# A change to a kernel

A Trainium2 kernel in Tile for eight cores. Each change is traced through the code before it is run; then its result is given, and at the end why.

## The inputs

From the reference program:

~~~python
kernel_name = 'mk_xattn_ffn_d1_seqx_r8_48dec6'
~~~

The reference program's inputs, by name, type and shape, before any split over the cores:

~~~text
x: bfloat16 [64, 64, 128]
ctx_1024: bfloat16 [64, 64, 128]
L0_xattn_Wq: bfloat16 [128, 128]
L0_xattn_bq: bfloat16 [128]
L0_xattn_Wk: bfloat16 [128, 128]
L0_xattn_bk: bfloat16 [128]
L0_xattn_Wv: bfloat16 [128, 128]
L0_xattn_bv: bfloat16 [128]
L0_xattn_Wo: bfloat16 [128, 128]
L0_xattn_bo: bfloat16 [128]
L0_ffn_gate_w: bfloat16 [8, 128]
L0_ffn_w1: bfloat16 [8, 128, 448]
L0_ffn_w2: bfloat16 [8, 448, 128]
L0_ffn_w3: bfloat16 [8, 128, 448]
~~~

## The kernel

This version passes the check below.

~~~python
import ml_dtypes
import numpy as np
import concourse.bass as bass
import concourse.tile as tile
from concourse import mybir
from concourse.libnrt import (
    PhysicalAddress,
    get_dma_mask_from_physical,
    logical_to_physical_core_id,
)
BF = mybir.dt.bfloat16
F32 = mybir.dt.float32
ALU = mybir.AluOpType
ACTF = mybir.ActivationFunctionType
AX = mybir.AxisListType
ENG = mybir.EngineType
NP = 4
EPS = 1e-5
CAP = 20
SCALE = float(1.0 / np.sqrt(8.0))
def input_shard_spec():
    eight = ("core_a", "core_b", "hbm")
    return {"x": (eight, None, None), "ctx_1024": (eight, None, None)}
def _constants():
    i = np.arange(128)
    ident = np.eye(128, dtype=np.float32)
    tri = ((i[:, None] // 64 == i[None, :] // 64) & (i[:, None] <= i[None, :])).astype(np.float32)
    qmask = ((i[:, None] // 8) % 8 == np.arange(8)[None, :]).astype(np.float32)
    slot = np.arange(40)
    mine = slot[None, :] // CAP == i[:, None] // 64
    code = np.where(mine, slot[None, :] % CAP + 1, -1).astype(np.float32)
    codes = np.repeat(code[:, :, None], 8, axis=2).reshape(128, 320)
    first = np.concatenate([ident, -ident, qmask], axis=1).astype(ml_dtypes.bfloat16)
    third = np.concatenate([tri, codes], axis=1).astype(ml_dtypes.bfloat16)
    return first, third
def kernel(tc, ins, outs):
    nc = tc.nc
    out = outs[0]
    V, S, G, T = nc.vector, nc.scalar, nc.gpsimd, nc.tensor
    first, third = _constants()
    c1_dram = nc.inline_tensor(first, name="consts_a")
    c3_dram = nc.inline_tensor(third, name="consts_b")
    with (
        tc.sbuf_pool(name="keep", bufs=1) as keep,
        tc.sbuf_pool(name="work", bufs=2) as work,
        tc.psum_pool(name="ps", bufs=1) as ps,
    ):
        turn = {}
        def bank(kind, shape, dt=F32):
            ids = {"sc": (0, 1), "st": (2, 3, 4), "m": (5, 6)}.get(kind, (kind,))
            n = turn.get(kind, 0)
            turn[kind] = n + 1
            k = ids[n % len(ids)]
            return ps.tile(shape, dt, tag=f"bank{k}", name=f"bank{k}")
        x_sb = keep.tile([128, NP, 128], BF, name="x_sb")
        c_sb = keep.tile([128, 2, 2, 128], BF, name="c_sb")
        c1 = keep.tile([128, 264], BF, name="c1")
        c3 = keep.tile([128, 128 + 320], BF, name="c3")
        w_sb = keep.tile([128, 4, 128], BF, name="w_sb")
        bias = keep.tile([128, 3], BF, name="bias")
        bo = keep.tile([1, 128], BF, name="bo")
        gw = keep.tile([8, 128], BF, name="gw")
        w1 = keep.tile([128, 8, 512], BF, name="w1")
        w3 = keep.tile([128, 8, 512], BF, name="w3")
        w2 = keep.tile([128, 8, 4, 128], BF, name="w2")
        def tok(ap):
            return ap.rearrange("b s d -> (b s) d").rearrange("(p t) d -> t p d", t=128)
        def pairs(ap):
            return ap.rearrange("b s d -> (b s) d").rearrange("(h m y) d -> m h y d", m=128, y=2)
        xv, cv = tok(ins["x"]), pairs(ins["ctx_1024"])
        nc.sync.dma_start(out=c1[:], in_=c1_dram[:, :])
        nc.scalar.dma_start(out=c_sb[:], in_=cv)
        nc.sync.dma_start(out=w_sb[:, 1, :], in_=ins["L0_xattn_Wk"][:, :])
        nc.scalar.dma_start(out=x_sb[:, 0:1], in_=xv[:, 0:1])
        nc.sync.dma_start(out=bias[:, 1:2], in_=ins["L0_xattn_bk"][:].unsqueeze(1))
        nc.sync.dma_start(out=w_sb[:, 0, :], in_=ins["L0_xattn_Wq"][:, :])
        nc.sync.dma_start(out=bias[:, 0:1], in_=ins["L0_xattn_bq"][:].unsqueeze(1))
        nc.sync.dma_start(out=x_sb[:, 1:2], in_=xv[:, 1:2])
        nc.sync.dma_start(out=w_sb[:, 2, :], in_=ins["L0_xattn_Wv"][:, :])
        nc.sync.dma_start(out=x_sb[:, 2:4], in_=xv[:, 2:4])
        nc.sync.dma_start(out=w_sb[:, 3, :], in_=ins["L0_xattn_Wo"][:, :])
        nc.sync.dma_start(out=c3[:], in_=c3_dram[:, :])
        nc.sync.dma_start(out=bias[:, 2:3], in_=ins["L0_xattn_bv"][:].unsqueeze(1))
        nc.sync.dma_start(out=bo[:], in_=ins["L0_xattn_bo"][:].unsqueeze(0))
        nc.sync.dma_start(out=gw[:], in_=ins["L0_ffn_gate_w"][:, :])
        for h in range(2):
            e = slice(4 * h, 4 * h + 4)
            nc.sync.dma_start(out=w1[:, e, 0:448], in_=ins["L0_ffn_w1"][e].rearrange("e d f -> d e f"))
            nc.sync.dma_start(out=w3[:, e, 0:448], in_=ins["L0_ffn_w3"][e].rearrange("e d f -> d e f"))
            for q in range(4):
                nc.sync.dma_start(
                    out=w2[:, 4 * h + q, 0:3],
                    in_=ins["L0_ffn_w2"][4 * h + q, 0:384].rearrange("(c p) d -> p c d", p=128),
                )
            nc.sync.dma_start(
                out=w2[0:64, e, 3], in_=ins["L0_ffn_w2"][e, 384:448].rearrange("e p d -> p e d")
            )
        S.preload_act_table_set("natural_log_exp_and_others")
        ident = c1[:, 0:128]
        nident = c1[:, 128:256]
        qmask = c1[:, 256:264]
        tri = c3[:, 0:128]
        codes = c3[:, 128:448].rearrange("p (c e) -> p c e", e=8)
        warm = keep.tile([128, 512], BF, name="warm")
        eps = keep.tile([128, 1], F32, name="eps")
        vbd = keep.tile([128, 8, 8, 2, 9], BF, name="vbd")
        ones = keep.tile([128, 128], BF, name="ones")
        comb = keep.tile([128, NP, 8, 64], BF, name="comb")
        gbuf = [keep.tile([128, 2, 2, 64], BF, name=f"gbuf{k}") for k in range(6)]
        kmask = keep.tile([128, 8, 64], BF, name="kmask")
        x1f = keep.tile([128, NP, 128], F32, name="x1f")
        ebase = keep.tile([128, 16], F32, name="ebase")
        mhalf = keep.tile([128, 1], F32, name="mhalf")
        wT = keep.tile([128, 4, 128], BF, name="wT")
        cT = keep.tile([128, NP, 128], BF, name="cT")
        kT = keep.tile([128, NP, 128], BF, name="kT")
        kx = keep.tile([128, 8, 8, 64], BF, name="kx")
        qT = keep.tile([128, NP, 128], BF, name="qT")
        xT = keep.tile([128, NP, 128], BF, name="xT")
        xn = keep.tile([128, NP, 128], BF, name="xn")
        cb = keep.tile([128, 128], BF, name="cb")
        gT = keep.tile([128, 8], BF, name="gT")
        wqT, wkT, wvT, woT = (wT[:, n, :] for n in range(4))
        st1 = keep.tile([128, NP, 6], F32, name="st1")
        mv1 = keep.tile([128, NP, 2], F32, name="mv1")
        rs1 = keep.tile([128, NP], F32, name="rs1")
        x1 = keep.tile([128, NP, 128], BF, name="x1")
        xn2 = keep.tile([128, NP, 128], BF, name="xn2")
        lg = keep.tile([128, NP, 8], F32, name="lg")
        top = keep.tile([128, NP, 8], F32, name="top")
        sel = keep.tile([128, NP, 8], BF, name="sel")
        posk = keep.tile([128, NP, 8], BF, name="posk")
        disp = keep.tile([128, NP, 40, 8], BF, name="disp")
        xd = keep.tile([128, 2, 8, 2, 40], BF, name="xd")
        dl = keep.tile([128, NP, 8], F32, name="dl")
        ex = keep.tile([128, NP, 8], F32, name="ex")
        sm = keep.tile([128, NP], F32, name="sm")
        rsm = keep.tile([128, NP], F32, name="rsm")
        pr = keep.tile([128, NP, 8], BF, name="pr")
        cbT = keep.tile([128, 2, 8, 128], BF, name="cbT")
        ob = keep.tile([128, NP, 128], BF, name="ob")
        gath = keep.tile([128, 2, 8, 2, 128], BF, name="gath")
        def fills():
            V.memset(warm[:], 0.0)
            V.memset(eps[:], EPS)
            V.memset(mhalf[:], -0.5)
            V.memset(ebase[:], float(np.e))
            V.memset(vbd[:], 0.0)
            for j2 in range(2):
                V.memset(vbd[64 * j2 : 64 * j2 + 64, :, :, j2, 8:9], 1.0)
        def late_fills():
            G.memset(ones[:], 1.0)
            G.memset(cb[:], 0.0)
            for g in gbuf:
                G.memset(g[:], 0.0)
            G.memset(w1[:, :, 448:512], 0.0)
            G.memset(w3[:, :, 448:512], 0.0)
            G.memset(w2[64:128, :, 3], 0.0)
            G.memset(comb[:], 0.0)
        def keep_warm(n, cols=512):
            pz = bank(7, [128, 512])
            for k in range(n):
                T.matmul(pz[:, 0:cols], warm[:, 0:128], warm[:, 0:cols])
        def load_w(n):
            pw = bank("m", [128, 128], BF)
            T.transpose(pw[:], w_sb[:, n, :], ident)
            S.copy(wT[:, n], pw[:])
        def load_ctx(h, copy):
            pc = bank("m", [128, 2, 128], BF)
            for y in range(2):
                T.transpose(pc[:, y, :], c_sb[:, h, y, :], ident)
            copy(
                cT[:, 2 * h : 2 * h + 2].rearrange("d p (b y i) -> d (p b) y i", b=2, y=2),
                pc[:].rearrange("d y (b i) -> d b y i", b=4),
            )
        def keys(p0, p1):
            n = p1 - p0
            pk = bank("st", [128, n, 128])
            T.matmul(pk[:].rearrange("d p t -> d (p t)"), wkT, cT[:, p0:p1].rearrange("d p t -> d (p t)"))
            S.activation(kT[:, p0:p1], pk[:], ACTF.Identity, bias=bias[:, 1:2])
        def mask_keys(eng, p):
            return eng.tensor_tensor(
                kx[:, 2 * p : 2 * p + 2],
                kT[:, p].rearrange("d (b k) -> d b k", b=2).unsqueeze(2).broadcast_to([128, 2, 8, 64]),
                kmask[:].unsqueeze(1).broadcast_to([128, 2, 8, 64]),
                ALU.mult,
            )
        def stats1(p0, p1):
            for p in range(p0, p1):
                V.bn_stats(st1[:, p], x_sb[:, p, :])
                V.bn_aggr(mv1[:, p], st1[:, p])
            S.activation(rs1[:, p0:p1], mv1[:, p0:p1, 1], ACTF.Ln, bias=eps[:])
            S.activation(rs1[:, p0:p1], rs1[:, p0:p1], ACTF.Exp, scale=-0.5)
        def norm1(p):
            V.tensor_scalar(
                xn[:, p, :], x_sb[:, p, :], mv1[:, p, 0:1], rs1[:, p : p + 1], ALU.subtract, ALU.mult
            )
        def queries(p0, p1, kind="st"):
            n = p1 - p0
            px = bank("m", [128, n, 128], BF)
            for p in range(p0, p1):
                T.transpose(px[:, p - p0, :], xn[:, p, :], ident)
            S.copy(xT[:, p0:p1], px[:])
            pq = bank(kind, [128, n, 128])
            T.matmul(pq[:].rearrange("d p t -> d (p t)"), wqT, xT[:, p0:p1].rearrange("d p t -> d (p t)"))
            S.activation(qT[:, p0:p1], pq[:], ACTF.Identity, bias=bias[:, 0:1])
        def values():
            pv = bank("st", [128, 8, 8, 8])
            for b in range(8):
                cols = cT[:].rearrange("d p t -> d (p t)")[:, 64 * b : 64 * b + 64]
                for j2 in range(2):
                    T.matmul(
                        pv[64 * j2 : 64 * j2 + 64, b],
                        cols,
                        wvT.rearrange("d (h j e) -> d h j e", j=2, e=8)[:, :, j2],
                    )
            return pv
        def place_values(pv, b0, b1):
            for j2 in range(2):
                r = slice(64 * j2, 64 * j2 + 64)
                S.copy(vbd[r, b0:b1, :, j2, 0:8], pv[r, b0:b1])
        def out_bias():
            pcb = bank("m", [1, 128])
            T.matmul(pcb[:], bias[:, 2:3], woT)
            V.tensor_tensor(cb[0:1, :], pcb[:], bo[:], ALU.add)
            pg = bank("m", [128, 8], BF)
            T.transpose(pg[:], gw[:], ident[0:8, 0:8])
            V.tensor_copy(gT[:], pg[:])
        A = [dict() for p in range(NP)]
        def scores(p):
            a = A[p]
            a["sc"] = [bank("sc", [128, 8, 64]) for r in range(2)]
            for b2 in range(2):
                for r in range(2):
                    rows = slice(64 * r, 64 * r + 64)
                    T.matmul(
                        a["sc"][r][64 * b2 : 64 * b2 + 64],
                        qT[rows, p, 64 * b2 : 64 * b2 + 64],
                        kx[rows, 2 * p + b2].rearrange("d j k -> d (j k)"),
                    )
            a["mx"] = [work.tile([128, 8], BF, name=f"mx{r}", tag=f"mx{r}") for r in range(2)]
            a["pT"] = [work.tile([128, 4, 2, 64], BF, name=f"pT{r}", tag=f"pT{r}") for r in range(2)]
        def maxes(p, r):
            V.tensor_reduce(A[p]["mx"][r][:], A[p]["sc"][r][:], AX.X, ALU.max)
        def scores_t(p, spin=0):
            a = A[p]
            a["st"] = [bank("st", [128, 4, 2, 64]) for r in range(2)]
            for k in range(spin):
                T.matmul(a["st"][0][:].rearrange("k j b q -> k (j b q)"), warm[:, 0:128], warm[:])
            for jp in range(4):
                for b2 in range(2):
                    for r in range(2):
                        rows = slice(64 * r, 64 * r + 64)
                        T.matmul(
                            a["st"][r][:, jp, b2],
                            kx[rows, 2 * p + b2, 2 * jp : 2 * jp + 2].rearrange("d j k -> d (j k)"),
                            qT[rows, p, 64 * b2 : 64 * b2 + 64],
                            start=jp == 0 and b2 == 0,
                            stop=False,
                        )
        def less_max(p, r):
            a = A[p]
            for jp in range(4):
                for j2 in range(2):
                    h = 2 * jp + j2
                    T.matmul(
                        a["st"][r][64 * j2 : 64 * j2 + 64, jp],
                        a["mx"][r][:, h : h + 1].broadcast_to([128, 64]),
                        nident,
                        start=False,
                        stop=jp == 3,
                    )
        def expo(p, r):
            S.activation(A[p]["pT"][r][:], A[p]["st"][r][:], ACTF.Exp, scale=SCALE)
        def av(p, r):
            a = A[p]
            if r == 0:
                a["po"] = bank(7, [128, 8, 2, 9])
            for jp in range(4):
                for b2 in range(2):
                    T.matmul(
                        a["po"][64 * b2 : 64 * b2 + 64, 4 * r + jp],
                        a["pT"][r][:, jp, b2],
                        vbd[:, 2 * p + b2, 4 * r + jp].rearrange("k j d -> k (j d)"),
                    )
        def norm(p):
            a = A[p]
            rec = work.tile([128, 8, 2], F32, name="rec", tag="rec")
            V.reciprocal(rec[:], a["po"][:, :, :, 8])
            a["on"] = work.tile([128, 8, 2, 8], BF, name="on", tag="on")
            V.tensor_tensor(
                a["on"][:],
                a["po"][:, :, :, 0:8],
                rec[:].unsqueeze(3).broadcast_to([128, 8, 2, 8]),
                ALU.mult,
            )
        def turn_o(p, copy):
            a = A[p]
            pot = bank("m", [128, 128], BF)
            T.transpose(pot[:], a["on"][:].rearrange("q h j d -> q (h j d)"), ident)
            a["oT"] = work.tile([128, 128], BF, name="oT", tag="oT")
            copy(a["oT"][:], pot[:])
        def project(p, copy):
            py = bank("m", [128, 128])
            T.matmul(py[:], ident, x_sb[:, p, :], start=True, stop=False)
            T.matmul(py[:], ones[:], cb[:], start=False, stop=False)
            T.matmul(py[:], A[p]["oT"][:], woT, start=False, stop=True)
            copy(x1f[:, p, :], py[:])
            G.tensor_copy(x1[:, p, :], x1f[:, p, :])
        def stats2(p):
            a = A[p]
            st2 = work.tile([128, 6], F32, name="ln_st", tag="ln_st")
            a["mv"] = work.tile([128, 2], F32, name="ln_mv", tag="ln_mv")
            V.bn_stats(st2[:], x1f[:, p, :])
            V.bn_aggr(a["mv"][:], st2[:])
        def rstd2(p):
            a = A[p]
            a["rs"] = work.tile([128, 1], F32, name="ln_rs", tag="ln_rs")
            S.activation(a["rs"][:], a["mv"][:, 1:2], ACTF.Ln, bias=eps[:])
            S.activation(a["rs"][:], a["rs"][:], ACTF.Exp, scale=-0.5)
        def rstd2_pool(p):
            a = A[p]
            a["rs"] = work.tile([128, 1], F32, name="ln_rs", tag="ln_rs")
            V.tensor_scalar(a["rs"][:], a["mv"][:, 1:2], EPS, None, ALU.add)
            G.tensor_tensor(a["rs"][:], a["rs"][:], mhalf[:], ALU.pow)
        def norm2(p):
            a = A[p]
            V.tensor_scalar(
                xn2[:, p, :], x1f[:, p, :], a["mv"][:, 0:1], a["rs"][:], ALU.subtract, ALU.mult
            )
        def turn_x(p, copy):
            a = A[p]
            pxt = bank("m", [128, 128], BF)
            T.transpose(pxt[:], xn2[:, p, :], ident)
            a["x2T"] = work.tile([128, 128], BF, name="x2T", tag="x2T")
            copy(a["x2T"][:], pxt[:])
        def logits(p):
            plg = bank("m", [128, 8])
            T.matmul(plg[:], A[p]["x2T"][:], gT[:])
            V.tensor_copy(lg[:, p], plg[:])
            V.max(top[:, p, :], lg[:, p, :])
        sh = [128, 2, 8]
        def select(h):
            hp = slice(2 * h, 2 * h + 2)
            V.tensor_tensor(sel[:, hp], lg[:, hp], top[:, hp, 1:2].broadcast_to(sh), ALU.is_ge)
            ppos = bank("m", [128, 2, 8])
            T.matmul(ppos[:], tri, sel[:, hp])
            V.tensor_tensor(dl[:, hp], lg[:, hp], top[:, hp, 0:1].broadcast_to(sh), ALU.subtract)
            V.tensor_tensor(posk[:, hp], ppos[:], sel[:, hp], ALU.mult)
        def exp_probs(h):
            hp = slice(2 * h, 2 * h + 2)
            S.activation(ex[:, hp], dl[:, hp], ACTF.Exp)
        def exp_probs_pool(h):
            hp = slice(2 * h, 2 * h + 2)
            G.tensor_tensor(
                ex[:, hp].rearrange("t p e -> t (p e)"), ebase[:],
                dl[:, hp].rearrange("t p e -> t (p e)"), ALU.pow,
            )
        def slots(p):
            V.tensor_tensor(
                disp[:, p],
                posk[:, p].unsqueeze(1).broadcast_to([128, 40, 8]),
                codes,
                ALU.is_equal,
            )
        def dispatch(p):
            pd = bank("m", [128, 40, 8])
            T.matmul(pd[:], xn2[:, p, :], disp[:, p])
            S.copy(xd[:, p // 2, :, p % 2, :], pd[:].rearrange("d c e -> d e c"))
        def probs(h):
            hp = slice(2 * h, 2 * h + 2)
            V.tensor_reduce(sm[:, hp], ex[:, hp], AX.X, ALU.add)
            V.reciprocal(rsm[:, hp], sm[:, hp])
            V.tensor_tensor(pr[:, hp], ex[:, hp], rsm[:, hp].unsqueeze(2).broadcast_to(sh), ALU.mult)
            for p in (2 * h, 2 * h + 1):
                G.tensor_tensor(
                    comb[:, p, :, 0:40],
                    disp[:, p].rearrange("t c e -> t e c"),
                    pr[:, p].unsqueeze(2).broadcast_to([128, 8, 40]),
                    ALU.mult,
                )
        def combine_weights(h, kind):
            pct = bank(kind, [128, 8, 128], BF)
            for p2 in range(2):
                for e in range(8):
                    T.transpose(pct[64 * p2 : 64 * p2 + 64, e, :], comb[:, 2 * h + p2, e, :], ident)
            V.tensor_copy(cbT[:, h], pct[:])
        X = [dict() for k in range(16)]
        PF = [None, None]
        def residual(h):
            PF[h] = [bank(p2, [128, 128]) for p2 in range(2)]
            for p2 in range(2):
                T.matmul(PF[h][p2][:], ident, x1[:, 2 * h + p2, :], start=True, stop=False)
        def hidden(k):
            h, e = divmod(k, 8)
            a = X[k]
            a["h1"] = bank(2 + 2 * (k % 2), [128, 4, 80])
            a["h3"] = bank(3 + 2 * (k % 2), [128, 4, 80])
            rhs = xd[:, h, e].rearrange("d p c -> d (p c)")
            for c in range(4):
                T.matmul(a["h1"][:, c, :], w1[:, e, 128 * c : 128 * c + 128], rhs)
            for c in range(4):
                T.matmul(a["h3"][:, c, :], w3[:, e, 128 * c : 128 * c + 128], rhs)
        def gate(k):
            a = X[k]
            a["g"] = []
            for u in range(2):
                sl = work.tile([128, 2, 80], BF, name=f"sl{u}", tag=f"sl{u}")
                S.activation(sl[:], a["h1"][:, 2 * u : 2 * u + 2], ACTF.Silu)
                g = gbuf[2 * (k % 3) + u]
                V.tensor_tensor(
                    g[:, :, :, 0:40],
                    a["h3"][:, 2 * u : 2 * u + 2].rearrange("f k (p c) -> f k p c", p=2),
                    sl[:].rearrange("f k (p c) -> f k p c", p=2),
                    ALU.mult,
                )
                a["g"].append(g)
        def down(k):
            a, e = X[k], k % 8
            pe = bank(6 + k % 2, [128, 128])
            for c in range(4):
                T.matmul(
                    pe[:], a["g"][c // 2][:, c % 2].rearrange("f p c -> f (p c)"), w2[:, e, c, :],
                    start=c == 0, stop=c == 3,
                )
            a["eo"] = eos[k % 8]
            S.copy(a["eo"][:], pe[:])
        def combine(ks):
            for k in ks:
                h, e = divmod(k, 8)
                for p2 in range(2):
                    r = slice(64 * p2, 64 * p2 + 64)
                    T.matmul(PF[h][p2][:], cbT[r, h, e, :], X[k]["eo"][r, :], start=False, stop=e == 7)
        eos = [keep.tile([128, 128], BF, name=f"eo{k}") for k in range(8)]
        def finish(h):
            S.copy(ob[:, 2 * h, :], PF[h][0][:])
            V.tensor_copy(ob[:, 2 * h + 1, :], PF[h][1][:])
        rows = out.rearrange("b s d -> (b s) d").rearrange("(r h p t) d -> t h r p d", r=8, h=2, t=128)
        def gather(cc, h):
            arr = cc.sems[h]
            hp = slice(2 * h, 2 * h + 2)
            for arm in tc.SwitchCoreId([ENG.Pool, ENG.SP], n=256):
                rank = arm.logical % 8
                if rank == 0:
                    nc.sync.dma_start(out=rows[:, h, 0], in_=ob[:, hp])
                    inc = 0
                    for r in range(1, 8):
                        src = logical_to_physical_core_id(
                            arm.logical % 128 + r, arm.node_id_4 & 1, trn_type="TRN2"
                        )
                        inc += get_dma_mask_from_physical(src, arm.pa.phys).bit_count()
                    if h == 0:
                        cc.wait_entry_barrier(synchronizes=[gath[:]])
                    cc.wait_inc(arr, inc, acquire=[gath[:, h]])
                    for p in range(2):
                        nc.sync.dma_start(out=rows[:, h, 1:8, p], in_=gath[:, h, 1:8, p])
                else:
                    root = logical_to_physical_core_id(
                        arm.logical % 128 - rank, arm.node_id_4 & 1, trn_type="TRN2"
                    )
                    to = PhysicalAddress.from_phys(root, node_id=arm.node_id_4)
                    cc.remote_dma(
                        gath[:, h, rank], ob[:, hp], remote_sem=arr, pid=to.pnc, routing_id=to.rid,
                        dma_engine_mask=get_dma_mask_from_physical(arm.pa.phys, root),
                    )
        fills()
        MAN = {ENG.PE, ENG.Activation, ENG.DVE, ENG.Pool}
        with tc.manual_schedule(engines=MAN):
            keep_warm(5)
            keep_warm(1, 256)
            V.tensor_copy(kmask[:], qmask.unsqueeze(2).broadcast_to([128, 8, 64]))
            load_ctx(0, V.tensor_copy)
            load_w(1)
            keep_warm(1)
            stats1(0, 1)
            keys(0, 1)
            load_w(0)
            load_ctx(1, S.copy)
            keep_warm(2, 256)
            norm1(0)
            keys(1, 2)
            queries(0, 1)
            mask_keys(V, 0)
            stats1(1, 2)
            keep_warm(1, 256)
            mask_keys(V, 1)
            norm1(1)
            keys(2, 4)
            load_w(2)
            scores(0)
            keep_warm(2)
            queries(1, 2)
            scores_t(0, 1)
            maxes(0, 0)
            mask_keys(G, 2)
            mask_keys(G, 3)
            late_fills()
            pv = values()
            less_max(0, 0)
            expo(0, 0)
            place_values(pv, 0, 2)
            maxes(0, 1)
            stats1(2, 4)
            keep_warm(2)
            for i in range(NP):
                if i + 1 < NP:
                    scores(i + 1)
                less_max(i, 1)
                if i == 0:
                    norm1(2)
                    norm1(3)
                if i > 0:
                    norm(i - 1)
                if i > 1:
                    stats2(i - 2)
                    rstd2(i - 2)
                expo(i, 1)
                av(i, 0)
                if i == 0:
                    place_values(pv, 2, 8)
                    load_w(3)
                    queries(2, 4, "m")
                if i > 0:
                    turn_o(i - 1, S.copy)
                if i > 2:
                    logits(i - 3)
                if i + 1 < NP:
                    scores_t(i + 1, 1)
                    maxes(i + 1, 0)
                if i == 0:
                    out_bias()
                if i > 1:
                    norm2(i - 2)
                if i > 0:
                    project(i - 1, S.copy)
                if i > 1:
                    turn_x(i - 2, S.copy)
                if i + 1 < NP:
                    less_max(i + 1, 0)
                    maxes(i + 1, 1)
                    expo(i + 1, 0)
                av(i, 1)
            logits(1)
            norm(3)
            select(0)
            turn_o(3, V.tensor_copy)
            stats2(2)
            rstd2(2)
            exp_probs(0)
            S.preload_act_table_set("silu_and_others")
            slots(0)
            slots(1)
            project(3, V.tensor_copy)
            dispatch(0)
            dispatch(1)
            stats2(3)
            rstd2_pool(3)
            norm2(2)
            turn_x(2, S.copy)
            probs(0)
            logits(2)
            hidden(0)
            norm2(3)
            turn_x(3, V.tensor_copy)
            logits(3)
            select(1)
        with tc.collective(replica_groups=[list(range(8))], shared_outs=[gath[:]], sems=2) as cc:
            with tc.manual_schedule(engines=MAN):
                hidden(1)
                gate(0)
                slots(2)
                slots(3)
                exp_probs_pool(1)
                for k in range(16):
                    if k + 1 < 16:
                        gate(k + 1)
                    down(k)
                    if k + 2 < 16:
                        hidden(k + 2)
                    if k == 0:
                        dispatch(2)
                        dispatch(3)
                    if k == 2:
                        combine_weights(0, 0)
                        residual(0)
                    if k == 5:
                        combine(range(0, 4))
                        probs(1)
                    if k == 8:
                        combine(range(4, 8))
                        finish(0)
                    if k == 9:
                        combine_weights(1, 0)
                        residual(1)
                    if k == 13:
                        combine(range(8, 12))
                combine(range(12, 16))
                finish(1)
            gather(cc, 0)
            gather(cc, 1)
~~~

## The check

Each version is built for the chip and then run in the instruction-level simulator with its race detector on. The run must end, and the outputs must be finite and agree with the reference within bounds. A version can fail by a data race, a semaphore race, a deadlock, NaN or inf, wrong values, a read of memory that it has not written, or a refusal by the build. The simulator fills memory that was never written with NaN and refuses most reads of bytes that still belong to an earlier tile. Tile gives a tile its slot at its first write; tiles of one tag take their slots in the order in which the code first writes them, while other ready work may be reordered; a deadlock over slots is found when the kernel is built.

## Change 1, to the kernel above

~~~diff
--- before.py
+++ after.py
@@ -68,21 +68,20 @@
         def pairs(ap):
             return ap.rearrange("b s d -> (b s) d").rearrange("(h m y) d -> m h y d", m=128, y=2)
         xv, cv = tok(ins["x"]), pairs(ins["ctx_1024"])
+        nc.sync.dma_start(out=x_sb[:, 0:1], in_=xv[:, 0:1])
+        nc.scalar.dma_start(out=c_sb[:], in_=cv)
         nc.sync.dma_start(out=c1[:], in_=c1_dram[:, :])
-        nc.scalar.dma_start(out=c_sb[:], in_=cv)
         nc.sync.dma_start(out=w_sb[:, 1, :], in_=ins["L0_xattn_Wk"][:, :])
-        nc.scalar.dma_start(out=x_sb[:, 0:1], in_=xv[:, 0:1])
+        nc.sync.dma_start(out=w_sb[:, 0, :], in_=ins["L0_xattn_Wq"][:, :])
+        nc.gpsimd.dma_start(out=x_sb[:, 1:4], in_=xv[:, 1:4])
+        nc.gpsimd.dma_start(out=w_sb[:, 2, :], in_=ins["L0_xattn_Wv"][:, :])
+        nc.gpsimd.dma_start(out=w_sb[:, 3, :], in_=ins["L0_xattn_Wo"][:, :])
         nc.sync.dma_start(out=bias[:, 1:2], in_=ins["L0_xattn_bk"][:].unsqueeze(1))
-        nc.sync.dma_start(out=w_sb[:, 0, :], in_=ins["L0_xattn_Wq"][:, :])
         nc.sync.dma_start(out=bias[:, 0:1], in_=ins["L0_xattn_bq"][:].unsqueeze(1))
-        nc.sync.dma_start(out=x_sb[:, 1:2], in_=xv[:, 1:2])
-        nc.sync.dma_start(out=w_sb[:, 2, :], in_=ins["L0_xattn_Wv"][:, :])
-        nc.sync.dma_start(out=x_sb[:, 2:4], in_=xv[:, 2:4])
-        nc.sync.dma_start(out=w_sb[:, 3, :], in_=ins["L0_xattn_Wo"][:, :])
-        nc.sync.dma_start(out=c3[:], in_=c3_dram[:, :])
         nc.sync.dma_start(out=bias[:, 2:3], in_=ins["L0_xattn_bv"][:].unsqueeze(1))
         nc.sync.dma_start(out=bo[:], in_=ins["L0_xattn_bo"][:].unsqueeze(0))
         nc.sync.dma_start(out=gw[:], in_=ins["L0_ffn_gate_w"][:, :])
+        nc.sync.dma_start(out=c3[:], in_=c3_dram[:, :])
         for h in range(2):
             e = slice(4 * h, 4 * h + 4)
             nc.sync.dma_start(out=w1[:, e, 0:448], in_=ins["L0_ffn_w1"][e].rearrange("e d f -> d e f"))
@@ -157,14 +156,14 @@
             G.memset(w3[:, :, 448:512], 0.0)
             G.memset(w2[64:128, :, 3], 0.0)
             G.memset(comb[:], 0.0)
-        def keep_warm(n, cols=512):
-            pz = bank(7, [128, 512])
+        def keep_warm(n, cols=512, kind=7):
+            pz = bank(kind, [128, 512])
             for k in range(n):
                 T.matmul(pz[:, 0:cols], warm[:, 0:128], warm[:, 0:cols])
-        def load_w(n):
+        def load_w(n, copy):
             pw = bank("m", [128, 128], BF)
             T.transpose(pw[:], w_sb[:, n, :], ident)
-            S.copy(wT[:, n], pw[:])
+            copy(wT[:, n], pw[:])
         def load_ctx(h, copy):
             pc = bank("m", [128, 2, 128], BF)
             for y in range(2):
@@ -196,11 +195,16 @@
                 xn[:, p, :], x_sb[:, p, :], mv1[:, p, 0:1], rs1[:, p : p + 1], ALU.subtract, ALU.mult
             )
         def queries(p0, p1, kind="st"):
+            turn_q(p0, p1)
+            make_q(p0, p1, kind)
+        def turn_q(p0, p1):
             n = p1 - p0
             px = bank("m", [128, n, 128], BF)
             for p in range(p0, p1):
                 T.transpose(px[:, p - p0, :], xn[:, p, :], ident)
             S.copy(xT[:, p0:p1], px[:])
+        def make_q(p0, p1, kind="st"):
+            n = p1 - p0
             pq = bank(kind, [128, n, 128])
             T.matmul(pq[:].rearrange("d p t -> d (p t)"), wqT, xT[:, p0:p1].rearrange("d p t -> d (p t)"))
             S.activation(qT[:, p0:p1], pq[:], ACTF.Identity, bias=bias[:, 0:1])
@@ -215,10 +219,10 @@
                         wvT.rearrange("d (h j e) -> d h j e", j=2, e=8)[:, :, j2],
                     )
             return pv
-        def place_values(pv, b0, b1):
+        def place_values(pv, b0, b1, copy):
             for j2 in range(2):
                 r = slice(64 * j2, 64 * j2 + 64)
-                S.copy(vbd[r, b0:b1, :, j2, 0:8], pv[r, b0:b1])
+                copy(vbd[r, b0:b1, :, j2, 0:8], pv[r, b0:b1])
         def out_bias():
             pcb = bank("m", [1, 128])
             T.matmul(pcb[:], bias[:, 2:3], woT)
@@ -334,16 +338,19 @@
             T.transpose(pxt[:], xn2[:, p, :], ident)
             a["x2T"] = work.tile([128, 128], BF, name="x2T", tag="x2T")
             copy(a["x2T"][:], pxt[:])
-        def logits(p):
-            plg = bank("m", [128, 8])
-            T.matmul(plg[:], A[p]["x2T"][:], gT[:])
-            V.tensor_copy(lg[:, p], plg[:])
+        def logits(p, note=True):
+            A[p]["lg"] = bank("m", [128, 8])
+            T.matmul(A[p]["lg"][:], A[p]["x2T"][:], gT[:])
+            if note:
+                note_logits(p)
+        def note_logits(p):
+            V.tensor_copy(lg[:, p], A[p]["lg"][:])
             V.max(top[:, p, :], lg[:, p, :])
         sh = [128, 2, 8]
-        def select(h):
+        def select(h, kind="m"):
             hp = slice(2 * h, 2 * h + 2)
             V.tensor_tensor(sel[:, hp], lg[:, hp], top[:, hp, 1:2].broadcast_to(sh), ALU.is_ge)
-            ppos = bank("m", [128, 2, 8])
+            ppos = bank(kind, [128, 2, 8])
             T.matmul(ppos[:], tri, sel[:, hp])
             V.tensor_tensor(dl[:, hp], lg[:, hp], top[:, hp, 0:1].broadcast_to(sh), ALU.subtract)
             V.tensor_tensor(posk[:, hp], ppos[:], sel[:, hp], ALU.mult)
@@ -363,8 +370,8 @@
                 codes,
                 ALU.is_equal,
             )
-        def dispatch(p):
-            pd = bank("m", [128, 40, 8])
+        def dispatch(p, kind="m"):
+            pd = bank(kind, [128, 40, 8])
             T.matmul(pd[:], xn2[:, p, :], disp[:, p])
             S.copy(xd[:, p // 2, :, p % 2, :], pd[:].rearrange("d c e -> d e c"))
         def probs(h):
@@ -466,107 +473,111 @@
         fills()
         MAN = {ENG.PE, ENG.Activation, ENG.DVE, ENG.Pool}
         with tc.manual_schedule(engines=MAN):
+            vcopy = V.tensor_copy
             keep_warm(5)
+            stats1(0, 1)
+            V.tensor_copy(kmask[:], qmask.unsqueeze(2).broadcast_to([128, 8, 64]))
+            load_ctx(0, S.copy)
+            load_w(1, vcopy)
+            norm1(0)
             keep_warm(1, 256)
-            V.tensor_copy(kmask[:], qmask.unsqueeze(2).broadcast_to([128, 8, 64]))
-            load_ctx(0, V.tensor_copy)
-            load_w(1)
-            keep_warm(1)
-            stats1(0, 1)
+            load_w(0, vcopy)
             keys(0, 1)
-            load_w(0)
+            turn_q(0, 1)
             load_ctx(1, S.copy)
-            keep_warm(2, 256)
-            norm1(0)
+            keep_warm(1, 256)
+            make_q(0, 1)
+            mask_keys(V, 0)
             keys(1, 2)
-            queries(0, 1)
-            mask_keys(V, 0)
-            stats1(1, 2)
+            stats1(1, 4)
+            keys(2, 4)
             keep_warm(1, 256)
-            mask_keys(V, 1)
-            norm1(1)
-            keys(2, 4)
-            load_w(2)
             scores(0)
             keep_warm(2)
-            queries(1, 2)
-            scores_t(0, 1)
+            scores_t(0)
             maxes(0, 0)
+            norm1(1)
+            turn_q(1, 2)
+            load_w(2, vcopy)
+            make_q(1, 2)
+            maxes(0, 1)
+            mask_keys(V, 1)
             mask_keys(G, 2)
             mask_keys(G, 3)
             late_fills()
-            pv = values()
             less_max(0, 0)
             expo(0, 0)
-            place_values(pv, 0, 2)
-            maxes(0, 1)
-            stats1(2, 4)
-            keep_warm(2)
+            pv = values()
+            place_values(pv, 0, 2, S.copy)
+            norm1(2)
+            norm1(3)
+            turn_q(2, 4)
+            make_q(2, 4, "m")
             for i in range(NP):
                 if i + 1 < NP:
                     scores(i + 1)
                 less_max(i, 1)
-                if i == 0:
-                    norm1(2)
-                    norm1(3)
                 if i > 0:
                     norm(i - 1)
+                expo(i, 1)
                 if i > 1:
-                    stats2(i - 2)
-                    rstd2(i - 2)
-                expo(i, 1)
+                    norm2(i - 2)
                 av(i, 0)
                 if i == 0:
-                    place_values(pv, 2, 8)
-                    load_w(3)
-                    queries(2, 4, "m")
+                    place_values(pv, 2, 8, vcopy)
+                    load_w(3, vcopy)
                 if i > 0:
                     turn_o(i - 1, S.copy)
-                if i > 2:
-                    logits(i - 3)
+                if i > 1:
+                    turn_x(i - 2, S.copy)
                 if i + 1 < NP:
                     scores_t(i + 1, 1)
                     maxes(i + 1, 0)
-                if i == 0:
-                    out_bias()
-                if i > 1:
-                    norm2(i - 2)
+                else:
+                    keep_warm(1, 512, "m")
                 if i > 0:
                     project(i - 1, S.copy)
                 if i > 1:
-                    turn_x(i - 2, S.copy)
+                    logits(i - 2, False)
                 if i + 1 < NP:
                     less_max(i + 1, 0)
                     maxes(i + 1, 1)
                     expo(i + 1, 0)
+                if i == 0:
+                    out_bias()
+                if i > 1:
+                    note_logits(i - 2)
+                if i > 0:
+                    stats2(i - 1)
+                    rstd2(i - 1)
                 av(i, 1)
-            logits(1)
+            select(0)
+            keep_warm(1, 512, "st")
             norm(3)
-            select(0)
-            turn_o(3, V.tensor_copy)
-            stats2(2)
-            rstd2(2)
+            turn_o(3, vcopy)
             exp_probs(0)
             S.preload_act_table_set("silu_and_others")
+            norm2(2)
             slots(0)
             slots(1)
-            project(3, V.tensor_copy)
+            turn_x(2, S.copy)
+            keep_warm(1, 512, "st")
+            project(3, vcopy)
             dispatch(0)
             dispatch(1)
+            logits(2)
             stats2(3)
             rstd2_pool(3)
-            norm2(2)
-            turn_x(2, S.copy)
             probs(0)
-            logits(2)
+            keep_warm(1, 512, "st")
             hidden(0)
             norm2(3)
-            turn_x(3, V.tensor_copy)
+            turn_x(3, vcopy)
+            hidden(1)
             logits(3)
-            select(1)
+            select(1, "sc")
         with tc.collective(replica_groups=[list(range(8))], shared_outs=[gath[:]], sems=2) as cc:
             with tc.manual_schedule(engines=MAN):
-                hidden(1)
                 gate(0)
                 slots(2)
                 slots(3)
@@ -578,8 +589,8 @@
                     if k + 2 < 16:
                         hidden(k + 2)
                     if k == 0:
-                        dispatch(2)
-                        dispatch(3)
+                        dispatch(2, "sc")
+                        dispatch(3, "sc")
                     if k == 2:
                         combine_weights(0, 0)
                         residual(0)
~~~

### Trace

1. The hunks, in order.
 - Loads: `x_sb[:, 0:1]` and `c1` on SP; `x_sb[:, 1:4]`, Wv and Wo move to the gpsimd queue; `c3` loads after `gw`.
 - `keep_warm` gains `kind`; `load_w` and `place_values` gain `copy`.
 - `queries` splits into `turn_q` and `make_q`.
 - `logits` splits off `note_logits`; `select` and `dispatch` gain `kind`.
 - The manual schedule is rewritten: norms, stats2, values and place_values move. `scores_t(0)` loses its spin. Warm matmuls use "m" and "st". `hidden(1)` leaves the collective block and precedes `logits(3)`; `select(1, "sc")`, `dispatch(2, "sc")` and `dispatch(3, "sc")` use banks 0 and 1.

2. Loads. Every tile part still has one writer: x columns 0:1 and 1:4, w_sb 0 to 3, bias 0 to 2. The Trainium skill's page "DMA: Bandwidth & Descriptors" allows plain copies from GpSimd, and no order between DMAs is needed because destinations are disjoint. The same tensors went over HWDGE before without a cast, so dtypes match. Consumers wait by tile dependency. Closed.

3. Signatures. Calls are `load_w(1, vcopy)`, `(0, vcopy)`, `(2, vcopy)`, `(3, vcopy)`, and `place_values(pv, 0, 2, S.copy)`, `(pv, 2, 8, vcopy)`. All match, and `vcopy` is bound before use. VectorE reads PSUM bf16 or fp32 and writes SBUF at the same partitions, which is legal.

4. Early producers. Does anything read before its writer?
 - `norm1(0)` follows `stats1(0, 1)`; `eps` comes from `fills()`.
 - `keys(0, 1)` follows `load_ctx(0)` and `load_w(1)`; `make_q(0, 1)` follows `load_w(0)` and `turn_q(0, 1)`.
 - `mask_keys(V, 0)` has kmask and kT[0]. `keys(2, 4)` follows `load_ctx(1)`.
 - `stats1(1, 4)` precedes `norm1(1)`, `norm1(2)` and `norm1(3)`.
 - `scores(1)` at i=0 needs qT[1] and kx 2 and 3: `make_q(1, 2)` and `mask_keys(V, 1)` are earlier.
 - `values()` follows `load_w(2, vcopy)`. `av(0, 0)` needs vbd b=0,1, placed by the ScalarE call. b=2..7 are placed at i=0, before `av(1, 0)`.
 - `out_bias` needs woT: `load_w(3, vcopy)` is earlier in i=0, and the cb memset is in `late_fills()`.
 No early read.

5. The lost spin. Does `st[0]` of p=0 start clean? `start=jp == 0 and b2 == 0` sets the first matmul of each r; its output spans 128 partitions. The "PSUM — Partial Sum Buffer" page of the Trainium skill says such a matmul clears the bits of the whole bank over the written quadrants, and later ones overwrite where the bit is clear. The jp loop covers all 4×2 blocks, and `less_max` then adds. The intervening `turn_q(1, 2)`, `load_w(2)` and `make_q(1, 2)` go to banks 6, 5 and 2, not 3 or 4. The spin was throwaway data.

6. "st" banks (2,3,4), counted.
 - n0 keys(0,1)→2; n1 make_q→3; n2 keys(1,2)→4; n3 keys(2,4)→2.
 - n4,5 scores_t(0)→3,4; n6 make_q(1,2)→2; n7 values→3.
 - values needs st(0)[0] free: `expo(0, 0)` stands above it.
 - scores_t(1)→4,2 at i=0: st(0)[1] was read by `expo(0, 1)` and make_q's bank by ACT.
 - scores_t(2)→3,4 at i=1: pv's last reader was in i=0, st(1)[0]'s was `expo(1, 0)`.
 - scores_t(3)→2,3 at i=2: `expo(1, 1)` and `expo(2, 0)` are past.
 - Warm tiles n14→4, n15→2, n16→3: `expo(2, 1)`, `expo(3, 0)` and `expo(3, 1)` are past.
 - `hidden(0)` then takes 2,3 and `hidden(1)` takes 4,5. No cycle here.

7. "m" banks. The question is whether `logits(3)`, now behind `hidden(1)`, lands in bank 5. Bank 5 would hold h3 of k=1 until `gate(1)`, which DVE reaches only after `note_logits(3)`: that would be a deadlock. Counting, even→5:
 - 0 ctx0, 1 w1, 2 w0, 3 turn_q0, 4 ctx1, 5 turn_q1, 6 w2, 7 turn_q(2,4), 8 make_q(2,4), 9 w3, 10 and 11 out_bias.
 - i=1: 12 turn_o, 13 project.
 - i=2: 14 turn_o, 15 turn_x, 16 project, 17 logits(0).
 - i=3: 18 turn_o, 19 turn_x, 20 keep_warm, 21 project, 22 logits(1).
 - 23 select(0), 24 turn_o(3), 25 turn_x(2), 26 project(3), 27 and 28 dispatches, 29 logits(2), 30 turn_x(3), 31 logits(3).
 n31 is bank 6. turn_x(3) at n30 holds bank 5, but its `vcopy` precedes `hidden(1)`. The parity saves it.

8. Deferred `note_logits`. Between `logits(i - 2, False)` and the note for i=2 and 3, only `less_max`, `maxes`, `expo` stand, and `out_bias` runs only at i=0; no "m" tile is first written there. `select(0)` finds lg and top for p=0,1 written. `select(1, "sc")` has p=2,3.

9. "sc" banks. Scores use n0..7, so select(1) is n8→0, dispatch(2) n9→1, dispatch(3) n10→0. Bank 0's scores(3) tile was read by `maxes(3, 0)`; ppos is read by posk's multiply before dispatch(3). At k=2, `combine_weights(0, 0)` and `residual(0)` follow dispatch's `S.copy`. At k=9 the PF[0] pair was read by `finish(0)` at k=8. Closed.

10. Banks 6 and 7. `down(0)` takes 6 after logits(3) was noted. Pre-loop warm tiles in 7 end before `av(0, 0)`; po(p) is read by `norm(p)` before `av(p+1, 0)`. po(3) is read by `norm(3)` before `down(1)`.

11. Work slots, bufs=2. ln_mv and ln_rs: p=2 is written at i=3 after `norm2(0)` at i=2; p=3 after `norm2(1)`. pT0 of p=2, written at the end of i=1, takes p=0's slot, whose `av(0, 0)` is earlier. `on`, `oT`, `x2T`, `mx0` and `mx1` each finish before the second successor.

12. Activation tables. `rstd2(2)` now runs at i=3 and `exp_probs(0)` before `preload_act_table_set("silu_and_others")`; later Pool forms handle p=3 and half 1. No Exp follows on ScalarE. The tail's order norm2(2), turn_x(2), logits(2) holds, and xd half 0 is complete before `hidden(0)` and `hidden(1)`.

13. Bank sharing. Pv is read by ACT and later by DVE in bank 3. The Trainium skill makes same-bank access by two engines a collision, and the per-tensor bank dependency orders them. Row tiles still write separate banks, and successors in a bank wait for a read of the row-tiled tile.

14. Weighing. Every tile's last access precedes the next first write of its tag, and every read follows its writer, so program order is a feasible schedule. The riskiest change is `hidden(1)` ahead of `logits(3)`; the count placing `logits(3)` in bank 6 closes it. The forecast is a pass, with small doubt for unseen builder checks on the gpsimd loads.

Verdict before the run: it passes the check (chance of passing: 88 in 100).

### Result

The version passed the check.

## Why change 1 passed

A near version deadlocked:

~~~text
concourse.bass_interp.DeadlockException: Deadlock detected!
Tile bank5_758 (needed by I-759, InstMatmult from kernel.py::354) is waiting for a slot of tag 'bank5' (without tag= or offset=, a tile's tag is its name) of pool 'ps' (bufs=1); all of that tag's slots are held by bank5_744.
If the tiles on a line above must be live at the same time, raise bufs= for their tag or give some of them another tag.
Core 0, ins I-761, InstTensorTensor from kernel.py::356 deadlocked waiting for instruction I-759, InstMatmult from kernel.py::354 to complete in instruction I-761
[cut]
~~~

From that version to this one:

~~~diff
--- before.py
+++ after.py
@@ -348,8 +348,8 @@
             V.max(top[:, p, :], lg[:, p, :])
         sh = [128, 2, 8]
-        def select(h):
+        def select(h, kind="m"):
             hp = slice(2 * h, 2 * h + 2)
             V.tensor_tensor(sel[:, hp], lg[:, hp], top[:, hp, 1:2].broadcast_to(sh), ALU.is_ge)
-            ppos = bank("m", [128, 2, 8])
+            ppos = bank(kind, [128, 2, 8])
             T.matmul(ppos[:], tri, sel[:, hp])
             V.tensor_tensor(dl[:, hp], lg[:, hp], top[:, hp, 0:1].broadcast_to(sh), ALU.subtract)
@@ -371,6 +371,6 @@
                 ALU.is_equal,
             )
-        def dispatch(p):
-            pd = bank("m", [128, 40, 8])
+        def dispatch(p, kind="m"):
+            pd = bank(kind, [128, 40, 8])
             T.matmul(pd[:], xn2[:, p, :], disp[:, p])
             S.copy(xd[:, p // 2, :, p % 2, :], pd[:].rearrange("d c e -> d e c"))
@@ -576,5 +576,5 @@
             hidden(1)
             logits(3)
-            select(1)
+            select(1, "sc")
         with tc.collective(replica_groups=[list(range(8))], shared_outs=[gath[:]], sems=2) as cc:
             with tc.manual_schedule(engines=MAN):
@@ -590,6 +590,6 @@
                         hidden(k + 2)
                     if k == 0:
-                        dispatch(2)
-                        dispatch(3)
+                        dispatch(2, "sc")
+                        dispatch(3, "sc")
                     if k == 2:
                         combine_weights(0, 0)
~~~

The place most likely to break is the `ppos` tile of `select(1, "sc")`, which is first written after `hidden(1)` has filled bank 5. `hidden(1)` puts `h3` in bank 3 + 2·1 = 5. That tile's last reader is the VectorE multiply in `gate(1)`, which stands inside the collective block, behind `select(1)` on VectorE.

Counted from 0, `logits(3)` is "m" tile 31 (bank 6), so a `ppos` of kind "m" would be tile 32, bank 5. The near version had exactly that. Its message shows `bank5_758`, needed by matmul I-759, waiting on `bank5_744`, and I-761, an InstTensorTensor, waiting for I-759. The first hunk starts at line 348, so line 354, I-759, is `T.matmul(ppos[:], tri, sel[:, hp])` and line 356, I-761, is the `posk` multiply; by the count, `bank5_744` is the `h3` of `hidden(1)`. `slots(2)`, ahead of `gate(1)` on VectorE, reads the `posk` that I-761 writes, so `gate(1)` never releases the bank.

With "sc", `ppos` is tile 8 of that kind, bank 0, whose scores tile `maxes(3, 0)` has already read. The deciding rule comes from the message and the code: one slot per bank tag, held until its tile's last access, while manual order fixes each listed engine inside a region; here `slots(2)`, which reads `posk`, ties `gate(1)` to `select(1)`. In the kernel before the change, `select(1)` stood ahead of `hidden(1)`, so bank 5 was not yet held by `h3`.

The trace in hindsight. The forecast was right. Step 9 decided it, with `ppos` at "sc" tile 8, bank 0; step 7 supplied the mechanism, a bank 5 tile blocked until `gate(1)`. Recounting gives the same "m" numbers up to 31 and "st" numbers up to 16. Step 7 tested only `logits(3)` and did not follow the count to tile 32, so step 14 names the parity of `logits(3)` as the main protection and omits the `select(1, "sc")` argument, which mattered equally. The pass settles the doubt over builder checks on the gpsimd loads; behaviour on a chip is not run.

To carry over. When a block that fills fixed PSUM banks is moved ahead of rotating-bank tiles in a manual schedule, count the bank of every later tile up to the block's reader, and check that none needs a bank whose release stands, on its engine, behind an instruction that waits for that tile.
